# A change to a kernel

A Trainium2 kernel in raw Bass. Each change is traced through the code before it is run; then its result is given, and at the end why.

## The inputs

From the reference program:

~~~python
kernel_name = 'mk_gnn_ffn_d2_gnn_r32_12fd2e'
~~~

The reference program's inputs, by name, type and shape:

~~~text
x: float32 [3125, 256]
src: int32 [50000]
dst: int32 [50000]
L0_gnn_W1: float32 [256, 256]
L0_gnn_b1: float32 [256]
L0_gnn_W2: float32 [256, 256]
L0_gnn_b2: float32 [256]
L0_ffn_W_fx: float32 [256, 512]
L0_ffn_b_fx: float32 [512]
L0_ffn_W_x: float32 [256, 512]
L0_ffn_b_x: float32 [512]
L0_ffn_W_slice: float32 [64, 64]
L0_ffn_b_slice: float32 [64]
L0_ffn_W_q: float32 [64, 64]
L0_ffn_W_k: float32 [64, 64]
L0_ffn_W_v: float32 [64, 64]
L0_ffn_W_out: float32 [512, 256]
L0_ffn_b_out: float32 [256]
L0_ffn_temperature: float32 [1, 8, 1, 1]
L1_gnn_Wq: float32 [256, 256]
L1_gnn_bq: float32 [256]
L1_gnn_Wk: float32 [256, 256]
L1_gnn_bk: float32 [256]
L1_gnn_Wv: float32 [256, 256]
L1_gnn_bv: float32 [256]
L1_gnn_Wp: float32 [256, 256]
L1_gnn_bp: float32 [256]
L1_gnn_ln_g: float32 [256]
L1_gnn_ln_b: float32 [256]
L1_gnn_W1: float32 [1024, 256]
L1_gnn_b1: float32 [1024]
L1_gnn_W2: float32 [256, 1024]
L1_gnn_b2: float32 [256]
L1_ffn_router_w: float32 [32, 256]
L1_ffn_router_b: float32 [32]
L1_ffn_W1: float32 [32, 256, 64]
L1_ffn_b1: float32 [32, 64]
L1_ffn_W2: float32 [32, 64, 256]
L1_ffn_b2: float32 [32, 256]
~~~

## The kernel

This version passes the check below. Parts that the changes do not touch are left out, as marked.

~~~python
from contextlib import ExitStack
import numpy as np
import concourse.bass as bass
from concourse import mybir
F32 = mybir.dt.float32
BF16 = mybir.dt.bfloat16
I32 = mybir.dt.int32
U32 = mybir.dt.uint32
ALU = mybir.AluOpType
ACT = mybir.ActivationFunctionType
AX = mybir.AxisListType.X
P = 128
NODES = 3125
EDGES = 50000
C = 256
KC = C // P
TILES = -(-NODES // P)
ROWS = TILES * P
CHUNKS = -(-EDGES // P)
STEPS = CHUNKS + TILES - 1
STEP_UNROLL = 8
STEPS_RUN = -(-STEPS // STEP_UNROLL) * STEP_UNROLL
STEP_GROUPS = -(-(STEPS_RUN + 1) // P)
STEP_TABLE = STEP_GROUPS * P
ADD_LAG = 6
SPREAD_LAG = 2
PAD_DST = ROWS
U = 4
MEAN_CHUNKS = -(-CHUNKS // U) * U
SUMW = C + 1
H0, D0, G0 = 8, 64, 64
INNER = H0 * D0
H1, D1 = 8, 32
ACCW = C + H1
MLP = 4 * C
MC = MLP // P
EXPERTS, HID = 32, C // 4
EC = EXPERTS * HID // P
EPS = 1e-5
def early(t, n):
    return isinstance(t, int) and t < n
def pipeline(eng, count, unroll, stages, begin=None):
    depth = max(lag for lag, _ in stages)
    def turn(i, v):
        if begin is not None and v == 0:
            begin(i)
        for lag, body in stages:
            if isinstance(i, int) and not 0 <= i - lag < count:
                continue
            body(i - lag, (v - lag) % unroll)
    head = -(-(depth + unroll) // unroll)
    last = count // unroll
    for i in range(head * unroll):
        turn(i, i % unroll)
    with eng.Fori(head, last) as g:
        for v in range(unroll):
            turn(g * unroll + v, v)
    for i in range(last * unroll, count + depth):
        turn(i, i % unroll)
def landed(t, slot, unroll):
    return (t - slot) * (16 // unroll) + 16
class Chain:
    def __init__(self, eng, sem, start, length):
        self.eng, self.sem, self.start, self.length, self.n = eng, sem, start, length, 0
    def __call__(self, ins):
        ins.then_inc(self.sem, 1)
        self.n += 1
        assert self.n <= self.length
        self.eng.wait_ge(self.sem, self.start + self.n)
def chain(eng, sem, length, at=0):
    return lambda t: Chain(eng, sem, length * t + at, length)
WEIGHTS = ["l0_w1t", "l0_w2t", "l0_fx", "l0_slice_out", "l1_qt", "l1_kvt", "l1_pt", "l1_w1t", "l1_w2t",
           "router_t", "moe_w1", "moe_b1", "moe_w2", "moe_b2", "w_slice", "w_q", "w_k", "w_v", "b_fx_row",
           "l1_b1", "ln_g", "ln_b"]
BIASES = ["b1", "b2", "b_slice", "b_out", "bq", "bkv", "bp", "b2m", "router_b", "temperature"]
def layer_norm(dve, carry_waits, link, row, stats, mean_var, rstd, out, stats_ready, rstd_ready, count, out_ready):
    carry_waits(dve)
    link(dve.bn_stats(stats, row))
    carry_waits(dve)
    dve.bn_aggr(mean_var, stats).then_inc(stats_ready, 1)
    dve.wait_ge(stats_ready, count)
    dve.wait_ge(rstd_ready, count)
    dve.tensor_scalar(out, row, mean_var[:, 0:1], rstd, ALU.subtract, ALU.mult).then_inc(out_ready, 1)
def build(nc, a, out):
    with ExitStack() as ctx:
        def sem(name):
            return ctx.enter_context(nc.semaphore(name))
        def sb(name, shape, dt=F32):
            return ctx.enter_context(nc.sbuf_tensor(name, shape, dt))
        def dram(name, shape):
            return nc.dram_tensor(name, shape, F32, kind="Internal").ap()
        xn_dram = dram("xn_rows", (ROWS, C))
        kv_dram = dram("kv_rows", (ROWS, 2 * C))
        sums_dram = [dram(f"first_end_sums{u}", (ROWS + P, SUMW)) for u in range(U)]
        wt_dram = dram("slice_weights_t", (TILES, P, INNER))
        xn_rows = xn_dram.rearrange("(t p) c -> p t c", p=P)
        kv_rows = kv_dram.rearrange("(t p) c -> p t c", p=P)
        wt_rows = wt_dram.rearrange("t p n -> p t n")
        out_rows = out.rearrange("(t p) c -> p t c", p=P)
        s_fence = sem("fence")
        def carry_waits(eng):
            eng.sem_inc(s_fence, 1)
        def fence(eng, signal, value):
            eng.wait_ge(signal, value)
            carry_waits(eng)
        bank = [ctx.enter_context(nc.psum_tensor(f"bank{i}", [P, 512], F32)) for i in range(8)]
        x = sb("x", [P, TILES, C])
        acc = sb("acc", [P, TILES * ACCW])
        q_tab = sb("q_tab", [P, TILES * C])
        ident = sb("ident", [P, P])
        iota_row = sb("iota_row", [P, P])
        ones = sb("ones", [P, P])
        neg_half = sb("neg_half", [P, 1])
        valid = sb("valid", [P, TILES])
        src_step = sb("src_step", [P, STEP_TABLE])
        dst_step = sb("dst_step", [P, STEP_TABLE])
        acc_off = sb("acc_off", [1, STEP_TABLE + STEP_UNROLL], I32)
        q_off = sb("q_off", [1, STEP_TABLE + STEP_UNROLL], I32)
        w = {name: sb("w_" + name, list(a[name].shape)) for name in WEIGHTS}
        bias = {name: sb("b_" + name, [P, a[name].shape[1]]) for name in BIASES}
        slice_out = sb("slice_out", [P, INNER // P, C])
# ... lines 122 to 131 left out
        def normalize_stages(i):
# ... lines 133 to 136 left out
            def pool_stage(pool):
                def body(t, u):
                    fence(pool, stats_ready, base + t + 1)
                    pool.tensor_scalar(rs, mv[:, 1:2], EPS, None, ALU.add).then_inc(pool_chain, 1)
# ... lines 141 to 155 left out
        with ExitStack() as scope:
            def sc(name, shape, dt=F32):
                return scope.enter_context(nc.sbuf_tensor(name, shape, dt))
# ... lines 159 to 174 left out
            def _(sp):
# ... lines 176 to 179 left out
                for name in BIASES:
                    sp.dma_start(bias[name][:], a[name].broadcast_to((P, a[name].shape[1]))).then_inc(s_w, 16)
# ... lines 182 to 185 left out
            def _(pool):
                link = Chain(pool, s_pchain, 0, 2)
# ... lines 188 to 205 left out
            def _(dve):
                link = Chain(dve, s_dchain, 0, 8 + 3 * JR)
# ... lines 208 to 212 left out
                link(dve.tensor_scalar(tile_end[:], tile_no_i[:], float(P), float(P), ALU.mult, ALU.add))
# ... lines 214 to 221 left out
                link(dve.tensor_tensor(bound[:], bank[0][:, 0:TILES - 1], tile_no[:], ALU.add))
                for j in range(JR):
                    link(dve.tensor_scalar(passed[:], bound[:], step_no[:, j:j + 1], None, ALU.is_lt))
                    link(dve.tensor_reduce(step_tile[:, j:j + 1], passed[:], AX, ALU.add))
# ... lines 226 to 255 left out
        s_xn, s_xt, s_xtc = sem("a_xn_ready"), sem("a_xn_transposed"), sem("a_xnt_copied")
# ... lines 257 to 259 left out
        with ExitStack() as scope:
            def sc(name, shape, dt=F32):
                return scope.enter_context(nc.sbuf_tensor(name, shape, dt))
            xn = sc("a_xn", [P, 2, C])
            xnt = sc("a_xnt", [P, 2, C])
# ... lines 265 to 272 left out
            def _(sp):
                sp.dma_start(w_xt[:], a["w_xt"]).then_inc(s_wx, 16)
                sp.dma_start(b_x[:], a["b_x"]).then_inc(s_wx, 16)
                def store(t, u):
                    sp.wait_ge(s_xn, t + 1)
                    sp.dma_start(xn_rows[:, bass.ds(t, 1), :], xn[:, u:u + 1, :]).then_inc(s_store[u], 16)
                pipeline(sp, TILES, 2, [(0, store)])
# ... lines 280 to 282 left out
            def _(pool):
                pipeline(pool, TILES, 2, [(0, pool_norm(pool))])
            @block.vector
            def _(dve):
                link = Chain(dve, s_fchain, 0, 4)
                link(dve.tensor_scalar(inv_temp[:], bias["temperature"][:], 0.1, 5.0, ALU.max, ALU.min))
# ... lines 289 to 297 left out
                link(dve.tensor_tensor(b_logits[:].rearrange(per_head, h=H0), bank[2][:].rearrange(per_head, h=H0),
                                       bias["b_slice"][:].unsqueeze(1).broadcast_to((P, H0, G0)), ALU.add))
                dve.tensor_tensor(b_logits[:].rearrange(per_head, h=H0), b_logits[:].rearrange(per_head, h=H0),
                                  scale, ALU.mult).then_inc(s_fold, 1)
                dve.tensor_tensor(b1_mlp[:], bank[3][:, 0:MC], w["l1_b1"][:], ALU.add).then_inc(s_fold, 1)
# ... lines 303 to 305 left out
                link(dve.tensor_tensor(bias["b1"][:], bias["b1"][:], bias["b2"][:], ALU.add))
                dve.wait_ge(s_fold, 2 * KC + 2)
                def norm(t, u):
# ... lines 309 to 311 left out
                    link = Chain(dve, s_nchain, t, 1)
                    dve_norm(dve, link, x[:, bass.ds(t, 1), :].rearrange("p a c -> p (a c)"), xn[:, u, :], t, s_xn)
                def add(t, u):
                    dve.wait_ge(s_mm, t + 1)
                    row = x[:, bass.ds(t, 1), :].rearrange("p a c -> p (a c)")
                    link = Chain(dve, s_addchain, t, 1)
                    link(dve.tensor_tensor(row, row, bank[6 + u][:, 0:C], ALU.add))
                    dve.tensor_tensor(row, row, bias["b1"][:], ALU.add).then_inc(s_added, 1)
                pipeline(dve, TILES, 2, [(0, norm), (1, add)])
                dve.wait_ge(s_added, TILES)
            @block.scalar
            def _(act):
                def copy(t, u):
                    act.wait_ge(s_xt, t + 1)
                    if not early(t, 2):
                        act.wait_ge(s_mm, t - 1)
                    act.copy(xnt[:, u, :], bank[4 + u][:, 0:C]).then_inc(s_xtc, 1)
                pipeline(act, TILES, 2, [(0, copy)])
            @block.tensor
            def _(pe):
# ... lines 332 to 343 left out
                def turn_rows(t, u):
                    pe.wait_ge(s_xn, t + 1)
                    if not early(t, 2):
                        pe.wait_ge(s_xtc, t - 1)
                    for k in range(KC):
                        mm = pe.transpose(bank[4 + u][:, k * P:(k + 1) * P], xn[:, u, k * P:(k + 1) * P], ident[:])
                    mm.then_inc(s_xt, 1)
                def product(t, u):
# ... lines 352 to 354 left out
                    for k in range(KC):
                        mm = pe.matmul(bank[6 + u][:, 0:C], xnt[:, u, k * P:(k + 1) * P], w["l0_w1t"][:, k, :],
                                       start=(k == 0), stop=(k == KC - 1))
                    mm.then_inc(s_mm, 1)
                pipeline(pe, TILES, 2, [(0, turn_rows), (1, product)])
# ... lines 360 to 365 left out
        with ExitStack() as scope:
            def sc(name, shape, dt=F32):
                return scope.enter_context(nc.sbuf_tensor(name, shape, dt))
# ... lines 369 to 379 left out
            def _(sp):
# ... lines 381 to 390 left out
                pipeline(sp, MEAN_CHUNKS, U, [(0, load_first)])
            @block.scalar
            def _(act):
                act.wait_ge(s_cols, 32)
                def copy_total(c, u):
# ... lines 396 to 398 left out
                    act.copy(total[:, u, :], bank[u][:, 0:SUMW]).then_inc(s_total, 1)
                def fetch_index(c, u):
                    if not early(c, U):
                        act.wait_ge(s_land[u], landed(c, u, U) - 16)
                    act.copy(index[:, u:u + 1], second_cols[:, bass.ds(c, 1)]).then_inc(s_idx, 1)
                pipeline(act, MEAN_CHUNKS, U, [(0, fetch_index), (2, copy_total)])
            @block.gpsimd
            def _(pool):
# ... lines 407 to 420 left out
                def add(c, u):
# ... lines 422 to 425 left out
                    pool.indirect_dma_start(out=sums_dram[u], in_=total[:, u, :], in_offset=None,
                                            out_offset=bass.IndirectOffsetOnAxis(ap=target[:, u:u + 1], axis=0),
                                            compute_op=ALU.add).then_inc(s_add[u], 16)
                pipeline(pool, MEAN_CHUNKS, U, [(0, gather), (2, add)])
# ... lines 430 to 432 left out
            def _(dve):
# ... lines 434 to 438 left out
                def compare(c, u):
# ... lines 440 to 446 left out
                    link = Chain(dve, s_dup, 4 * c, 4)
# ... lines 448 to 451 left out
                    dve.tensor_tensor(target[:, u:u + 1], dup[:], own, ALU.add).then_inc(s_target, 1)
                pipeline(dve, MEAN_CHUNKS, U, [(0, compare)])
            @block.tensor
            def _(pe):
# ... lines 456 to 462 left out
                pipeline(pe, MEAN_CHUNKS, U, [(1, sum_equal)])
# ... lines 464 to 466 left out
        s_xn, s_xt, s_xtc = sem("b_xn_ready"), sem("b_xn_transposed"), sem("b_xnt_copied")
        s_log, s_shift, s_exp, s_wgt = sem("b_logits_ready"), sem("b_shifted"), sem("b_exp_ready"), sem("b_weights_ready")
        s_wsum, s_u, s_wt, s_wtc = sem("b_weights_summed"), sem("b_sliced"), sem("b_weights_transposed"), sem("b_wt_copied")
        s_c0, s_c1, s_c2, s_c3 = sem("b_mean_chain"), sem("b_norm_chain"), sem("b_shift_chain"), sem("b_weigh_chain")
# ... lines 471 to 474 left out
        with ExitStack() as scope:
            def sc(name, shape, dt=F32):
                return scope.enter_context(nc.sbuf_tensor(name, shape, dt))
            mean, meant = sc("b_mean", [P, 2, C]), sc("b_meant", [P, 2, C])
            xn, xnt = sc("b_xn", [P, 2, C]), sc("b_xnt", [P, 2, C])
# ... lines 480 to 487 left out
            def _(sp):
# ... lines 489 to 497 left out
                pipeline(sp, TILES, 2, [(0, load), (4, store)])
# ... lines 499 to 501 left out
            def _(pool):
                pool.memset(wsum[:], 0.0).then_inc(s_init, 1)
                pool.wait_ge(s_init, 1)
                def sum_weights(t, u):
# ... lines 506 to 508 left out
                    pool.tensor_tensor(wsum[:], wsum[:], soft_flat[:, u, :], ALU.add).then_inc(s_wsum, 1)
                pipeline(pool, TILES, 2, [(3, sum_weights), (1, pool_norm(pool))])
                pool.wait_ge(s_wsum, TILES)
            @block.vector
            def _(dve):
                def node_mean(t, u):
# ... lines 515 to 517 left out
                    link = Chain(dve, s_c0, 3 * t, 3)
                    link(dve.tensor_reduce(sums_of[:], sums[:, u, :, :].rearrange("p k w -> p w k"), AX, ALU.add))
# ... lines 520 to 523 left out
                def add_and_norm(t, u):
# ... lines 525 to 527 left out
                    link = Chain(dve, s_c1, 2 * t, 2)
                    row = x[:, bass.ds(t, 1), :].rearrange("p a c -> p (a c)")
                    link(dve.tensor_tensor(row, row, bank[1][:, 0:C], ALU.add))
                    dve_norm(dve, link, row, xn[:, u, :], t, s_xn)
                def shift(t, u):
# ... lines 533 to 536 left out
                    link = Chain(dve, s_c2, 2 * t, 2)
                    link(dve.tensor_tensor(soft_flat[:, u, :], bank[3][:], b_logits[:], ALU.add))
# ... lines 539 to 541 left out
                def weigh(t, u):
                    dve.wait_ge(s_exp, t + 1)
                    link = Chain(dve, s_c3, 3 * t, 3)
                    link(dve.tensor_reduce(hsum[:], soft[:, u, :, :], AX, ALU.add))
# ... lines 546 to 549 left out
                pipeline(dve, TILES, 2, [(3, weigh), (2, shift), (1, add_and_norm), (0, node_mean)])
            @block.scalar
            def _(act):
                def copy_wt(t, u):
# ... lines 554 to 556 left out
                    act.copy(wt[:, u, :], bank[7][:]).then_inc(s_wtc, 1)
# ... lines 558 to 560 left out
                def copy_xnt(t, u):
# ... lines 562 to 564 left out
                    act.copy(xnt[:, u, :], bank[2][:, 0:C]).then_inc(s_xtc, 1)
                def copy_meant(t, u):
# ... lines 567 to 569 left out
                    act.copy(meant[:, u, :], bank[0][:, 0:C]).then_inc(s_meantc, 1)
                pipeline(act, TILES, 2, [(3, copy_wt), (2, exponent), (1, copy_xnt), (0, copy_meant)])
            @block.tensor
            def _(pe):
                def slices(t, u):
                    pe.wait_ge(s_wgt, t + 1)
                    for m in range(INNER // P):
                        mm = pe.matmul(bank[5 + m // 2][:, (m % 2) * C:(m % 2 + 1) * C], soft_flat[:, u, m * P:(m + 1) * P],
                                       xn[:, u, :], start=(early(t, 1) and m % 2 == 0), stop=False, skip_group_check=True)
# ... lines 579 to 584 left out
                def logits(t, u):
# ... lines 586 to 588 left out
                    for k in range(KC):
                        mm = pe.matmul(bank[3][:], xnt[:, u, k * P:(k + 1) * P], w_logits[:, k, :],
                                       start=(k == 0), stop=(k == KC - 1))
                    mm.then_inc(s_log, 1)
                def project_mean(t, u):
                    pe.wait_ge(s_meantc, t + 1)
                    if not early(t, 1):
                        pe.wait_ge(s_xn, t)
# ... lines 597 to 600 left out
                def turn_xn(t, u):
                    pe.wait_ge(s_xn, t + 1)
                    if not early(t, 1):
                        pe.wait_ge(s_xtc, t)
                    for k in range(KC):
                        mm = pe.transpose(bank[2][:, k * P:(k + 1) * P], xn[:, u, k * P:(k + 1) * P], ident[:])
# ... lines 607 to 614 left out
                pipeline(pe, TILES, 2, [(3, slices), (2, logits), (1, project_mean), (1, turn_xn), (0, turn_mean)])
        s_cv, s_cp, s_ca = sem("c_vector_steps"), sem("c_tensor_steps"), sem("c_exp_ready")
        s_pack = sem("c_slice_out_packed")
        with ExitStack() as scope:
            def sc(name, shape, dt=F32):
                return scope.enter_context(nc.sbuf_tensor(name, shape, dt))
# ... lines 621 to 632 left out
            attended = acc[0:G0, H0 * C:2 * H0 * C].rearrange("p (h c) -> p h c", h=H0)
# ... lines 634 to 645 left out
            def _(dve):
                count = [0]
                def link(ins):
                    ins.then_inc(s_cv, 1)
                    count[0] += 1
                    dve.wait_ge(s_cv, count[0])
                dve.wait_ge(s_cp, T_NORM)
                link(dve.tensor_copy(norm[:], bank[0][:, 0:MI]))
                link(dve.tensor_scalar(share[:], norm[:], 1e-5, None, ALU.add))
# ... lines 655 to 675 left out
                link(dve.tensor_reduce(ssum[:], prob[:], AX, ALU.add))
# ... lines 677 to 683 left out
                for i in range(H0 // 2):
                    dve.wait_ge(s_cp, T_VOUT + 1 + i)
                    link(dve.tensor_copy(attended[:, 2 * i:2 * i + 2, :],
                                         bank[(5, 6, 7, 0)[i]][0:G0, :].rearrange("p (h c) -> p h c", h=2)))
                assert count[0] == C_LAST
# ... lines 689 to 735 left out
            def _(sp):
                sp.wait_ge(s_cv, C_LAST)
                pairs = attended.rearrange("p (m two) c -> p two m c", two=2)
# ... lines 739 to 742 left out
        s_o, s_xn, s_xt, s_xtc = sem("d_slices_ready"), sem("d_xn_ready"), sem("d_xn_transposed"), sem("d_xnt_copied")
        s_qkv, s_q, s_kv = sem("d_products_ready"), sem("d_queries_kept"), sem("d_kv_ready")
        s_c1, s_zero = sem("d_norm_chain"), sem("d_acc_zeroed")
        s_load = [sem(f"d_wt_landed{u}") for u in range(2)]
        s_store = [sem(f"d_kv_stored{u}") for u in range(2)]
        with ExitStack() as scope:
            def sc(name, shape, dt=F32):
                return scope.enter_context(nc.sbuf_tensor(name, shape, dt))
            wt = sc("d_wt", [P, 2, INNER])
            xn, xnt = sc("d_xn", [P, 2, C]), sc("d_xnt", [P, 2, C])
# ... lines 753 to 755 left out
            def _(sp):
# ... lines 757 to 760 left out
                pipeline(sp, TILES, 2, [(0, load)])
            @block.gpsimd
            def _(pool):
                pool.memset(acc[:], 0.0).then_inc(s_zero, 1)
                pipeline(pool, TILES, 2, [(0, pool_norm(pool))])
                pool.wait_ge(s_zero, 1)
            @block.vector
            def _(dve):
                def keep(t, u):
                    dve.wait_ge(s_qkv, t + 1)
                    dve.tensor_tensor(q_tab[:, bass.ds(t * C, C)], bank[4 + u][:, 0:C], bias["bq"][:], ALU.add
# ... lines 772 to 774 left out
                    dve.tensor_tensor(kv[:, u, :], bank[6 + u][:], bias["bkv"][:], ALU.add).then_inc(s_kv, 1)
                def add_and_norm(t, u):
# ... lines 777 to 779 left out
                    link = Chain(dve, s_c1, 3 * t, 3)
                    row = x[:, bass.ds(t, 1), :].rearrange("p a c -> p (a c)")
                    link(dve.tensor_tensor(row, row, bank[u][:, 0:C], ALU.add))
                    link(dve.tensor_tensor(row, row, bias["b_out"][:], ALU.add))
                    dve_norm(dve, link, row, xn[:, u, :], t, s_xn)
                pipeline(dve, TILES, 2, [(1, keep), (0, add_and_norm)])
                dve.wait_ge(s_q, TILES)
            @block.scalar
            def _(act):
                def copy_xnt(t, u):
# ... lines 790 to 792 left out
                    act.copy(xnt[:, u, :], bank[2 + u][:, 0:C]).then_inc(s_xtc, 1)
# ... lines 794 to 796 left out
                pipeline(act, TILES, 2, [(1, store), (0, copy_xnt)])
# ... lines 798 to 800 left out
            def _(pe):
                def project(t, u):
# ... lines 803 to 805 left out
                    for k in range(KC):
                        pe.matmul(bank[4 + u][:, 0:C], xnt[:, u, k * P:(k + 1) * P], w["l1_qt"][:, k, :],
                                  start=(k == 0), stop=(k == KC - 1))
                    for k in range(KC):
                        mm = pe.matmul(bank[6 + u][:], xnt[:, u, k * P:(k + 1) * P], w["l1_kvt"][:, k, :],
                                       start=(k == 0), stop=(k == KC - 1))
                    mm.then_inc(s_qkv, 1)
                def spread_slices(t, u):
                    pe.wait_ge(s_load[u], landed(t, u, 2))
                    if not early(t, 2):
                        pe.wait_ge(s_xn, t - 1)
# ... lines 817 to 820 left out
                def turn_xn(t, u):
                    pe.wait_ge(s_xn, t + 1)
                    if not early(t, 2):
                        pe.wait_ge(s_xtc, t - 1)
                    for k in range(KC):
                        mm = pe.transpose(bank[2 + u][:, k * P:(k + 1) * P], xn[:, u, k * P:(k + 1) * P], ident[:])
                    mm.then_inc(s_xt, 1)
                pipeline(pe, TILES, 2, [(1, project), (0, spread_slices), (0, turn_xn)])
# ... lines 829 to 833 left out
        with ExitStack() as scope:
            def sc(name, shape, dt=F32):
                return scope.enter_context(nc.sbuf_tensor(name, shape, dt))
# ... lines 837 to 847 left out
            def _(pool):
# ... lines 849 to 855 left out
                pipeline(pool, STEPS_RUN, E, [(0, gather)])
            @block.scalar
            def _(act):
# ... lines 859 to 863 left out
                def copy_onehot_t(s, u):
# ... lines 865 to 867 left out
                    act.copy(onehot_t[:, u % M, :], bank[u % 2][:, 0:P]).then_inc(s_ohc, 1)
                def fetch_index(s, u):
                    if not early(s, E):
                        fence(act, s_land[u], landed(s, u, E) - 16)
                    act.copy(index[:, u:u + 1], src_step[:, bass.ds(s, 1)]).then_inc(s_idx, 1)
                pipeline(act, STEPS_RUN, E, [(0, fetch_index), (3, exponent), (1, copy_onehot_t)])
            @block.vector
            def _(dve):
                heads = "p (h d) -> p h d"
                offsets = []
                def load_offsets(i):
                    offsets[:] = nc.values_load_multi_w_load_instructions(
                        acc_off[0:1, bass.ds(i, E)], engines=(mybir.EngineType.DVE,), min_val=0,
                        max_val=(TILES - 1) * ACCW)[1]
                def make_onehot(s, u):
                    if not early(s, E):
                        dve.wait_ge(s_sum, s - (E - 1))
                    dve.tensor_scalar(onehot[:, u, :], iota_row[:], dst_step[:, bass.ds(s, 1)], None,
                                      ALU.is_equal).then_inc(s_oh, 1)
                def product(s, u):
                    dve.wait_ge(s_qe, s + 1)
                    dve.wait_ge(s_land[u], landed(s, u, E))
                    dve.scalar_tensor_tensor(out=prod[:, u % 2, :], in0=bank[2 + u % 2][:, 0:C], scalar=float(D1) ** -0.5,
                                             in1=kv[:, u, 0:C], op0=ALU.mult, op1=ALU.mult).then_inc(s_prod, 1)
                def scores(s, u):
                    dve.wait_ge(s_prod, s + 1)
                    dve.tensor_reduce(score[:, u % M, :], prod[:, u % 2, :].rearrange(heads, h=H1), AX, ALU.add
                                      ).then_inc(s_c, 1)
                def clip(s, u):
                    dve.wait_ge(s_c, s + 1)
                    dve.tensor_scalar(score[:, u % M, :], score[:, u % M, :], 10.0, -10.0, ALU.min, ALU.max
                                      ).then_inc(s_clip, 1)
                def message(s, u):
                    dve.wait_ge(s_exp, s + 1)
                    dve.tensor_tensor(msg[:, u % M, 0:C].rearrange(heads, h=H1), kv[:, u, C:2 * C].rearrange(heads, h=H1),
                                      msg[:, u % M, C:ACCW].unsqueeze(2).broadcast_to((P, H1, D1)), ALU.mult
                                      ).then_inc(s_msg, 1)
                def accumulate(s, u):
                    dve.wait_ge(s_sum, s + 1)
                    if not early(s, 1):
                        dve.wait_ge(s_acc, s)
                    row = acc[:, bass.ds(offsets[(u + ADD_LAG) % E], ACCW)]
                    dve.tensor_tensor(row, row, bank[4 + u % 2][:, 0:ACCW], ALU.add).then_inc(s_acc, 1)
                pipeline(dve, STEPS_RUN, E, [(3, product), (4, message), (3, scores), (0, make_onehot), (3, clip),
                                             (ADD_LAG, accumulate)], load_offsets)
                dve.wait_ge(s_acc, STEPS_RUN)
            @block.tensor
            def _(pe):
                offsets = []
                def load_offsets(i):
                    offsets[:] = nc.values_load_multi_w_load_instructions(
                        q_off[0:1, bass.ds(i, E)], engines=(mybir.EngineType.PE,), min_val=0, max_val=(TILES - 1) * C)[1]
                def turn_onehot(s, u):
                    pe.wait_ge(s_oh, s + 1)
                    if not early(s, 2):
                        pe.wait_ge(s_ohc, s - 1)
                    pe.transpose(bank[u % 2][:, 0:P], onehot[:, u, :], ident[:]).then_inc(s_oht, 1)
                def spread_queries(s, u):
                    pe.wait_ge(s_ohc, s + 1)
                    if not early(s, 2):
                        pe.wait_ge(s_prod, s - 1)
                    pe.matmul(bank[2 + u % 2][:, 0:C], onehot_t[:, u % M, :],
                              q_tab[:, bass.ds(offsets[(u + SPREAD_LAG) % E], C)], start=True, stop=True
                              ).then_inc(s_qe, 1)
                def sum_messages(s, u):
                    pe.wait_ge(s_msg, s + 1)
                    if not early(s, 2):
                        pe.wait_ge(s_acc, s - 1)
                    pe.matmul(bank[4 + u % 2][:, 0:ACCW], onehot[:, u, :], msg[:, u % M, :], start=True, stop=True
                              ).then_inc(s_sum, 1)
                pipeline(pe, STEPS_RUN, E, [(5, sum_messages), (SPREAD_LAG, spread_queries), (1, turn_onehot)],
                         load_offsets)
        pool_norm1, dve_norm1 = normalize_stages(0)
        pool_norm2, dve_norm2 = normalize_stages(1)
        pool_norm3, dve_norm3 = normalize_stages(2)
        s_wv, s_wvt, s_wvtc, s_y = sem("f_attended_ready"), sem("f_attended_transposed"), sem("f_attended_t_copied"), sem("f_y_ready")
        s_feat, s_hn, s_hnt, s_hntc = sem("f_features_ready"), sem("f_hn_ready"), sem("f_hn_transposed"), sem("f_hnt_copied")
        s_hid, s_gelu, s_down = sem("f_hidden_ready"), sem("f_gelu_ready"), sem("f_down_ready")
        s_xn, s_xnt, s_xntc = sem("g_xn_ready"), sem("g_xn_transposed"), sem("g_xnt_copied")
        s_route, s_pick, s_pickt, s_picktc = sem("g_router_ready"), sem("g_pick_ready"), sem("g_pick_transposed"), sem("g_pick_t_copied")
        s_eh, s_relu, s_eo = sem("g_expert_hidden_ready"), sem("g_relu_ready"), sem("g_expert_out_ready")
        s_done, s_pre = sem("g_rows_done"), sem("g_constants_ready")
        s_c0, s_c1, s_c3, s_c4, s_c6 = sem("f_attended_chain"), sem("f_y_chain"), sem("f_down_chain"), sem("g_route_chain"), sem("g_out_chain")
        s_n0, s_n1, s_n3 = sem("f_feature_norm_chain"), sem("f_hn_chain"), sem("g_xn_chain")
        s_store = [sem(f"g_rows_stored{u}") for u in range(2)]
        with ExitStack() as scope:
# ... lines 954 to 960 stand in the diff
            e_hidden = units[:, 2 * MC:2 * (MC + EC), :].rearrange("p (u m) n -> p u m n", u=2)
            xn, xnt = sc("g_xn", [P, 2, C]), sc("g_xnt", [P, 2, C])
            logit, is_max, rank, best = (sc("g_" + n, [P, k]) for n, k in (("logit", EXPERTS), ("is_max", EXPERTS),
                                                                          ("rank", EXPERTS), ("best", 1)))
            pick = sc("g_pick", [P, 2, EXPERTS])
            pick_t, pick_tb = sc("g_pick_t", [EXPERTS, 2, P]), sc("g_pick_tb", [EXPERTS, 2, P], BF16)
            res = sc("g_res", [P, 2, C])
            block = scope.enter_context(nc.Block())
            QC = 4
            EQ = EC // QC
            @block.sync
            def _(sp):
                def store(t, u):
                    sp.wait_ge(s_done, t + 1)
                    sp.dma_start(out_rows[:, bass.ds(t, 1), :], res[:, u:u + 1, :]).then_inc(s_store[u], 16)
                pipeline(sp, TILES, 2, [(0, store)])
                for u in range(2):
# ... lines 978 to 984 stand in the diff
                def row_of(t):
                    return x[:, bass.ds(t, 1), :].rearrange("p a c -> p (a c)")
                def attended(t, u):
                    if not early(t, 2):
                        dve.wait_ge(s_wvt, t - 1)
                    link = Chain(dve, s_c0, 2 * t, 2)
                    link(dve.tensor_scalar(inv_den[:], acc[:, bass.ds(t * ACCW + C, H1)], 1e-30, None, ALU.max))
                    link(dve.reciprocal(inv_den[:], inv_den[:]))
                    dve.tensor_tensor(wv[:, u, :].rearrange(heads, h=H1),
                                      acc[:, bass.ds(t * ACCW, C)].rearrange(heads, h=H1),
                                      inv_den[:].unsqueeze(2).broadcast_to((P, H1, D1)), ALU.mult).then_inc(s_wv, 1)
                    dve_norm1(dve, Chain(dve, s_n0, t, 1), row_of(t), feat[:, u, :], t, s_feat)
# ... lines 997 to 1013 stand in the diff
                    dve_norm3(dve, Chain(dve, s_n3, t, 1), row_of(t), xn[:, u, :], t, s_xn)
                def route(t, u):
                    dve.wait_ge(s_route, t + 1)
                    if not early(t, 2):
                        dve.wait_ge(s_pickt, t - 1)
                    link = Chain(dve, s_c4, 5 * t, 5)
                    link(dve.tensor_tensor(logit[:], bank[1][:, C:C + EXPERTS], bias["router_b"][:], ALU.add))
                    link(dve.tensor_reduce(best[:], logit[:], AX, ALU.max))
                    link(dve.tensor_scalar(is_max[:], logit[:], best[:], None, ALU.is_equal))
                    link(dve.tensor_tensor(rank[:], is_max[:], countdown[:], ALU.mult))
                    link(dve.tensor_reduce(best[:], rank[:], AX, ALU.max))
                    dve.tensor_scalar(pick[:, u, :], countdown[:], best[:], None, ALU.is_equal).then_inc(s_pick, 1)
                def finish(t, u):
                    dve.wait_ge(s_eo, t + 1)
                    if not early(t, 2):
                        dve.wait_ge(s_store[u], landed(t, u, 2) - 16)
                    dve.scalar_tensor_tensor(out=res[:, u, :], in0=bank[3][:, 0:C], scalar=0.0, in1=row_of(t),
                                             op0=ALU.max, op1=ALU.add).then_inc(s_done, 1)
# ... lines 1032 to 1038 stand in the diff
                def relu(t, u):
                    for q in range(EQ):
                        act.wait_ge(s_eh, t * EQ + q + 1)
                        if q == 0 and not early(t, 2):
                            act.wait_ge(s_eo, t - 1)
                        for i in range(QC):
                            m = q * QC + i
                            ins = act.activation(e_hidden[:, u, m, :], bank[6 + q % 2][:, i * P:(i + 1) * P], ACT.Relu,
                                                 bias=w["moe_b1"][:, m:m + 1])
                        ins.then_inc(s_relu, 1)
                def copy_pick_t(t, u):
                    act.wait_ge(s_pickt, t + 1)
                    if not early(t, 2):
                        act.wait_ge(s_eo, t - 1)
                    act.copy(pick_t[:, u, :], bank[1][0:EXPERTS, C + P:C + 2 * P]).then_inc(s_picktc, 1)
                    act.copy(pick_tb[:, u, :], bank[1][0:EXPERTS, C + P:C + 2 * P]).then_inc(s_picktc, 1)
                def copy_xnt(t, u):
# ... lines 1056 to 1062 stand in the diff
                        act.wait_ge(s_down, t - 1)
                    for m in range(MC):
                        ins = act.activation(hidden[:, u, m, :], bank[4 + m // 4][:, (m % 4) * P:(m % 4 + 1) * P], ACT.Gelu,
                                             bias=b1_mlp[:, m:m + 1])
                    ins.then_inc(s_gelu, 1)
                def copy_hnt(t, u):
                    act.wait_ge(s_hnt, t + 1)
                    if not early(t, 2):
                        act.wait_ge(s_hid, t - 1)
                    act.copy(hnt[:, u, :], bank[0][:, 0:C]).then_inc(s_hntc, 1)
                def copy_wvt(t, u):
                    act.wait_ge(s_wvt, t + 1)
# ... lines 1075 to 1081 stand in the diff
                    for k in range(KC):
# ... lines 1083 to 1091 stand in the diff
                        pe.matmul(bank[3][:, 0:C], e_hidden[:, u, m, :], w["moe_w2"][:, m, :], start=(m == 0), stop=False)
                    pe.matmul(bank[3][:, 0:C], pick_t[:, u, :], w["moe_b2"][:], start=False, stop=True).then_inc(s_eo, 1)
                def experts_hidden(t, u):
                    pe.wait_ge(s_picktc, 2 * t + 2)
                    for m in range(EC):
                        q = m // QC
                        if m % QC == 0 and not early(t * EQ + q, 2):
                            pe.wait_ge(s_relu, t * EQ + q - 1)
                        cols, target = slice(m * P, (m + 1) * P), bank[6 + q % 2][:, (m % QC) * P:(m % QC + 1) * P]
                        for k in range(KC):
                            pe.matmul(target, w["moe_w1"][:, k, cols], xnt[:, u, k * P:(k + 1) * P], start=(k == 0), stop=False)
                        mm = pe.matmul(target, moe_mask[:, cols], pick_tb[:, u, :], start=False, stop=True)
                        if m % QC == QC - 1:
# ... lines 1105 to 1110 stand in the diff
                    mm.then_inc(s_route, 1)
                def turn_pick(t, u):
                    pe.wait_ge(s_pick, t + 1)
# ... lines 1114 to 1132 stand in the diff
                        pe.wait_ge(s_gelu, t)
                    for m in range(MC):
                        for k in range(KC):
                            mm = pe.matmul(bank[4 + m // 4][:, (m % 4) * P:(m % 4 + 1) * P],
                                           w["l1_w1t"][:, k, m * P:(m + 1) * P], hnt[:, u, k * P:(k + 1) * P],
# ... lines 1138 to 1160 stand in the diff
    import concourse.bacc as bacc
    from concourse.bass_utils import run_bass_kernel_spmd
    g = {k: np.asarray(v) for k, v in inputs.items()}
    def by_channel(m):
        return m.reshape(-1, P, m.shape[1]).transpose(1, 0, 2)
    pad = STEP_TABLE * P - EDGES
    src = np.pad(g["src"].astype(np.int32), (0, pad)).reshape(STEP_TABLE, P)
    dst = np.pad(g["dst"].astype(np.int32), (0, pad), constant_values=PAD_DST).reshape(STEP_TABLE, P)
    pad = MEAN_CHUNKS * P - EDGES
    first = np.pad(g["src"].astype(np.int32), (0, pad), constant_values=ROWS).reshape(MEAN_CHUNKS, P)
    second = np.pad(g["dst"].astype(np.int32), (0, pad)).reshape(MEAN_CHUNKS, P)
    moe_w1 = g["L1_ffn_W1"].transpose(1, 0, 2).reshape(C, EXPERTS * HID)
    mask = np.where(np.arange(EXPERTS * HID)[None] // HID == np.arange(EXPERTS)[:, None], 0.0, -1e30)
    arrays = {
        "x": np.pad(g["x"], ((0, ROWS - NODES), (0, 0))),
        "edge_rows": np.concatenate([src, dst], axis=1),
        "first_rows": first, "first_cols": first.T, "second_cols": second.T,
        "l0_w1t": by_channel(g["L0_gnn_W1"].T), "l0_w2t": by_channel(g["L0_gnn_W2"].T),
        "l0_fx": by_channel(g["L0_ffn_W_fx"]),
        "w_xt": g["L0_ffn_W_x"].T.reshape(H0, D0, C).transpose(1, 0, 2),
        "b_x": g["L0_ffn_b_x"].reshape(H0, D0).T,
        "w_slice": g["L0_ffn_W_slice"], "w_q": g["L0_ffn_W_q"], "w_k": g["L0_ffn_W_k"], "w_v": g["L0_ffn_W_v"],
        "b_fx_row": g["L0_ffn_b_fx"][None],
        "l0_slice_out": g["L0_ffn_W_out"].reshape(H0, D0, C).transpose(1, 0, 2),
        "l1_qt": by_channel(g["L1_gnn_Wq"].T),
        "l1_kvt": by_channel(np.concatenate([g["L1_gnn_Wk"].T, g["L1_gnn_Wv"].T], axis=1)),
        "l1_pt": by_channel(g["L1_gnn_Wp"].T),
        "l1_w1t": by_channel(g["L1_gnn_W1"].T), "l1_w2t": by_channel(g["L1_gnn_W2"].T),
        "l1_b1": g["L1_gnn_b1"].reshape(MC, P).T,
        "ln_g": g["L1_gnn_ln_g"].reshape(KC, P).T, "ln_b": g["L1_gnn_ln_b"].reshape(KC, P).T,
        "router_t": by_channel(g["L1_ffn_router_w"].T),
        "moe_w1": by_channel(moe_w1), "moe_b1": g["L1_ffn_b1"].reshape(EC, P).T,
        "moe_w2": by_channel(g["L1_ffn_W2"].reshape(EXPERTS * HID, C)), "moe_b2": g["L1_ffn_b2"],
        "moe_mask": mask.astype(ml_dtypes.bfloat16),
        "b1": g["L0_gnn_b1"][None], "b2": g["L0_gnn_b2"][None], "b_slice": g["L0_ffn_b_slice"][None],
        "b_out": g["L0_ffn_b_out"][None], "bq": g["L1_gnn_bq"][None],
        "bkv": np.concatenate([g["L1_gnn_bk"], g["L1_gnn_bv"]])[None],
        "bp": g["L1_gnn_bp"][None], "b2m": g["L1_gnn_b2"][None], "router_b": g["L1_ffn_router_b"][None],
        "temperature": g["L0_ffn_temperature"].reshape(1, H0),
    }
    arrays = {k: np.ascontiguousarray(v) for k, v in arrays.items()}
    nc = bacc.Bacc("TRN2", target_bir_lowering=False, num_devices=1)
    aps = {k: nc.dram_tensor("in_" + k, v.shape, mybir.dt.from_np(v.dtype), kind="ExternalInput").ap()
           for k, v in arrays.items()}
    out = nc.dram_tensor("out_rows", OUT_SHAPE, F32, kind="ExternalOutput").ap()
    build(nc, aps, out)
    r = run_bass_kernel_spmd(nc, [{"in_" + k: v for k, v in arrays.items()}], core_ids=[0])
    return r.results[0]["out_rows"][:NODES]
~~~

## The check

Each version is built for the chip and then run in the instruction-level simulator with its race detector on. The run must end, and the outputs must be finite and agree with the reference within bounds. A version can fail by a data race, a semaphore race, a deadlock, NaN or inf, wrong values, a read of memory that it has not written, or a refusal by the build. The simulator fills memory that was never written with NaN and refuses most reads of bytes that still belong to an earlier tile.

## Change 1, to the kernel above

~~~diff
--- before.py
+++ after.py
@@ -954,7 +954,8 @@
             def sc(name, shape, dt=F32):
                 return scope.enter_context(nc.sbuf_tensor(name, shape, dt))
             inv_den = sc("f_inv_den", [P, H1])
-            wv, wvt, feat, y = (sc("f_" + n, [P, 2, C]) for n in ("wv", "wvt", "feat", "y"))
+            wv, wvt, feat = (sc("f_" + n, [P, 2, C]) for n in ("wv", "wvt", "feat"))
+            y = sc("f_y", [P, C])
             hn, hnt = sc("f_hn", [P, 2, C]), sc("f_hnt", [P, 2, C])
             units = q_tab[:].rearrange("p (m n) -> p m n", n=P)
             hidden = units[:, 0:2 * MC, :].rearrange("p (u m) n -> p u m n", u=2)
@@ -978,7 +979,7 @@
                     sp.wait_ge(s_store[u], 16 * len(range(u, TILES, 2)))
             @block.gpsimd
             def _(pool):
-                pipeline(pool, TILES, 2, [(3, pool_norm3(pool)), (1, pool_norm2(pool)), (0, pool_norm1(pool))])
+                pipeline(pool, TILES, 2, [(5, pool_norm3(pool)), (2, pool_norm2(pool)), (0, pool_norm1(pool))])
             @block.vector
             def _(dve):
                 heads = "p (h d) -> p h d"
@@ -997,17 +998,17 @@
                 def y_and_norm(t, u):
                     dve.wait_ge(s_y, t + 1)
                     dve.wait_ge(s_feat, t + 1)
-                    link = Chain(dve, s_c1, 2 * t, 2)
-                    link(dve.tensor_tensor(y[:, u, :], bank[2][:, 0:C], feat[:, u, :], ALU.add))
-                    link(dve.tensor_tensor(y[:, u, :], y[:, u, :], bias["bp"][:], ALU.add))
+                    link = Chain(dve, s_c1, 3 * t, 3)
+                    link(dve.tensor_tensor(y[:], bank[2][:, 0:C], feat[:, u, :], ALU.add))
+                    link(dve.tensor_tensor(y[:], y[:], bias["bp"][:], ALU.add))
+                    link(dve.tensor_tensor(row_of(t), row_of(t), y[:], ALU.add))
                     if not early(t, 2):
                         dve.wait_ge(s_hnt, t - 1)
-                    dve_norm2(dve, Chain(dve, s_n1, t, 1), y[:, u, :], hn[:, u, :], t, s_hn)
+                    dve_norm2(dve, Chain(dve, s_n1, t, 1), y[:], hn[:, u, :], t, s_hn)
                 def down_and_norm(t, u):
                     dve.wait_ge(s_down, t + 1)
-                    link = Chain(dve, s_c3, 3 * t, 3)
+                    link = Chain(dve, s_c3, 2 * t, 2)
                     link(dve.tensor_tensor(row_of(t), row_of(t), bank[3][:, 0:C], ALU.add))
-                    link(dve.tensor_tensor(row_of(t), row_of(t), y[:, u, :], ALU.add))
                     link(dve.tensor_tensor(row_of(t), row_of(t), bias["b2m"][:], ALU.add))
                     if not early(t, 2):
                         dve.wait_ge(s_xnt, t - 1)
@@ -1032,7 +1033,7 @@
                 dve.tensor_scalar(countdown[:], iota_row[:, 0:EXPERTS], -1.0, float(EXPERTS), ALU.mult, ALU.add
                                   ).then_inc(s_pre, 1)
                 dve.wait_ge(s_pre, 1)
-                pipeline(dve, TILES, 2, [(6, finish), (4, route), (3, down_and_norm), (1, y_and_norm), (0, attended)])
+                pipeline(dve, TILES, 2, [(9, finish), (7, route), (5, down_and_norm), (2, y_and_norm), (0, attended)])
                 dve.wait_ge(s_done, TILES)
             @block.scalar
             def _(act):
@@ -1056,7 +1057,7 @@
                     act.wait_ge(s_xnt, t + 1)
                     if not early(t, 2):
                         act.wait_ge(s_eh, (t - 1) * EQ)
-                    act.copy(xnt[:, u, :], bank[1][:, 0:C]).then_inc(s_xntc, 1)
+                    act.copy(xnt[:, u, :], bank[0][:, 0:C]).then_inc(s_xntc, 1)
                 def gelu(t, u):
                     act.wait_ge(s_hid, t + 1)
                     if not early(t, 2):
@@ -1075,7 +1076,7 @@
                     if not early(t, 2):
                         act.wait_ge(s_y, t - 1)
                     act.copy(wvt[:, u, :], bank[2][:, 0:C]).then_inc(s_wvtc, 1)
-                pipeline(act, TILES, 2, [(5, relu), (4, copy_pick_t), (3, copy_xnt), (2, gelu), (1, copy_hnt), (0, copy_wvt)])
+                pipeline(act, TILES, 2, [(8, copy_pick_t), (8, relu), (1, copy_wvt), (6, copy_xnt), (4, gelu), (3, copy_hnt)])
             @block.tensor
             def _(pe):
                 def turn(t, rows, target, done):
@@ -1083,9 +1084,7 @@
                         mm = pe.transpose(target[:, k * P:(k + 1) * P], rows[:, k * P:(k + 1) * P], ident[:])
                     mm.then_inc(done, 1)
                 def experts_out(t, u):
-                    if not early(t, 1):
-                        pe.wait_ge(s_done, t)
-                    pe.wait_ge(s_xn, min(t + 3, TILES) if isinstance(t, int) else t + 3)
+                    pe.wait_ge(s_xn, min(t + 4, TILES) if isinstance(t, int) else t + 4)
                     for m in range(EC):
                         if m % QC == 0:
                             pe.wait_ge(s_relu, t * EQ + m // QC + 1)
@@ -1105,6 +1104,8 @@
                             mm.then_inc(s_eh, 1)
                 def router(t, u):
                     pe.wait_ge(s_xntc, t + 1)
+                    if not early(t, 1):
+                        pe.wait_ge(s_picktc, 2 * t)
                     for k in range(KC):
                         mm = pe.matmul(bank[1][:, C:C + EXPERTS], xnt[:, u, k * P:(k + 1) * P], w["router_t"][:, k, :],
                                        start=(k == 0), stop=(k == KC - 1))
@@ -1114,19 +1115,18 @@
                     pe.transpose(bank[1][0:EXPERTS, C + P:C + 2 * P], pick[:, u, :], ident[:]).then_inc(s_pickt, 1)
                 def down(t, u):
                     pe.wait_ge(s_gelu, t + 1)
-                    if not early(t, 1):
+                    if not early(t, 4):
+                        pe.wait_ge(s_done, t - 3)
+                    elif not early(t, 1):
                         pe.wait_ge(s_xn, t)
-                    if not early(t, 3):
-                        pe.wait_ge(s_done, t - 2)
                     for m in range(MC):
                         mm = pe.matmul(bank[3][:, 0:C], hidden[:, u, m, :], w["l1_w2t"][:, m, :],
                                        start=(m == 0), stop=(m == MC - 1))
                     mm.then_inc(s_down, 1)
                 def turn_xn(t, u):
                     pe.wait_ge(s_xn, t + 1)
-                    if not early(t, 1):
-                        pe.wait_ge(s_picktc, 2 * t)
-                    turn(t, xn[:, u, :], bank[1][:, 0:C], s_xnt)
+                    pe.wait_ge(s_hntc, min(t + 3, TILES) if isinstance(t, int) else t + 3)
+                    turn(t, xn[:, u, :], bank[0][:, 0:C], s_xnt)
                 def up(t, u):
                     pe.wait_ge(s_hntc, t + 1)
                     if not early(t, 1):
@@ -1138,23 +1138,27 @@
                                            start=(k == 0), stop=(k == KC - 1))
                     mm.then_inc(s_hid, 1)
                 def attention_out(t, u):
-                    pe.wait_ge(s_wvtc, t + 1)
+                    pe.wait_ge(s_wvtc, min(t + 2, TILES) if isinstance(t, int) else t + 2)
                     for k in range(KC):
                         mm = pe.matmul(bank[2][:, 0:C], wvt[:, u, k * P:(k + 1) * P], w["l1_pt"][:, k, :],
                                        start=(k == 0), stop=(k == KC - 1))
                     mm.then_inc(s_y, 1)
                 def turn_hn(t, u):
                     pe.wait_ge(s_hn, t + 1)
-                    if not early(t, 1):
+                    if not early(t, 3):
+                        pe.wait_ge(s_xntc, t - 2)
+                    elif not early(t, 1):
                         pe.wait_ge(s_hntc, t)
                     turn(t, hn[:, u, :], bank[0][:, 0:C], s_hnt)
                 def turn_wv(t, u):
                     pe.wait_ge(s_wv, t + 1)
-                    if not early(t, 1):
-                        pe.wait_ge(s_hn, t)
+                    if not early(t, 2):
+                        pe.wait_ge(s_hn, t - 1)
+                    elif t == 1:
+                        pe.wait_ge(s_wvtc, 1)
                     turn(t, wv[:, u, :], bank[2][:, 0:C], s_wvt)
-                pipeline(pe, TILES, 2, [(6, experts_out), (5, experts_hidden), (4, router), (4, turn_pick), (3, down), (3, turn_xn),
-                                        (2, up), (1, attention_out), (1, turn_hn), (0, turn_wv)])
+                pipeline(pe, TILES, 2, [(6, turn_xn), (8, turn_pick), (9, experts_out), (8, experts_hidden),
+                                        (7, router), (1, turn_wv), (5, down), (4, up), (3, turn_hn), (2, attention_out)])
 OUT_SHAPE = (ROWS, C)
 def kernel(**inputs):
     import ml_dtypes
~~~

### Trace

Step 1. The diff, hunk by hunk.
- `y` shrinks from [P, 2, C] to [P, C]. Only VectorE uses it.
- GpSimd lags go from 3/1/0 to 5/2/0.
- `y_and_norm` gains a third chained add of `y` into `row_of(t)`. `down_and_norm` loses that add, and its chain length becomes 2.
- VectorE lags become finish 9, route 7, down_and_norm 5, y_and_norm 2, attended 0.
- `copy_xnt` reads bank 0 instead of bank 1. ScalarE order becomes copy_pick_t 8, relu 8, copy_wvt 1, copy_xnt 6, gelu 4, copy_hnt 3.
- `experts_out` loses its `s_done` wait, and its `s_xn` wait becomes t+4.
- `router` gains a `s_picktc` wait.
- `down` gets new `s_done`/`s_xn` waits.
- `turn_xn` moves to bank 0 and waits on `s_hntc`.
- `attention_out`, `turn_hn` and `turn_wv` get new waits.
- TensorE order becomes turn_xn 6, turn_pick 8, experts_out 9, experts_hidden 8, router 7, turn_wv 1, down 5, up 4, turn_hn 3, attention_out 2.

Step 2. Loop shape. TILES is 25. For depth 9 the head is 6, so i = 0..11 is unrolled, the loop covers 12..23, and 24..33 is unrolled. In the loop t is not an int, so `early` is False; `down` then has t ≥ 7 and `turn_hn` has t ≥ 9, so the steady waits are the right branch. `t == 1` is tested only behind `early(t, 2)`. The `min` caps are not needed in the loop: `experts_out` reaches t = 14, `turn_xn` 17, `attention_out` 21.

Step 3. `y` and chains. `y_and_norm(t)` makes three links with start 3t, and `down_and_norm` two with start 2t; both match. All uses of `y` are on VectorE and linked but for the norm's last read, and the chain waits that VectorE passes before the next tile's write cover that one. The row is read by norm1 at step t, then receives y at step t+2 and the down product at t+5. The sum's terms are unchanged. `feat` slot u is read at step i by `y_and_norm(i-2)` before `attended(i)` rewrites it. This closes.

Step 4. Can the engines deadlock? At step i, TensorE `turn_xn(i-6)` needs `s_hntc` ≥ i-3, which is `copy_hnt(i-4)` from ScalarE step i-1, fed by `turn_hn(i-4)` of TensorE step i-1. `router(i-7)` needs `copy_pick_t(i-8)`, the first ScalarE item of step i, fed by `turn_pick(i-8)` earlier in the same TensorE step. `turn_hn(i-3)` needs `copy_xnt(i-6)`, which itself waits for `experts_hidden(i-8)`, already issued. `attention_out(i-2)` needs `copy_wvt(i-1)`, after `turn_wv(i-1)`. `down(i-5)` needs `finish(i-9)`, fed by `experts_out(i-9)` earlier. No cycle appears.

Step 5. Bank 1. `router(t)` waits for both copies of tile t-1, and follows `turn_pick(t-1)`, which waited for `route(t-1)`. `turn_pick(t)` waits for `s_pick` t+1, so the router columns have been read. Ordered throughout, the tail included.

Step 6. Bank 2. In a middle trip `turn_wv(t)` waits `s_hn` ≥ t-1, so the product of t-2 has been read; `attention_out(t)` waits for `copy_wvt(t+1)`. At t = 0 and 1, `s_wvtc` ≥ 1 covers it. In the tail, i = 26, there is no `turn_wv`, and `attention_out(24)` finds `s_wvtc` ≥ 25 already met. Does anything order `y_and_norm(23)`'s read? `turn_hn(23)` comes just before it and waits `s_hn` ≥ 24. Closed.

Step 7. Bank 0, middle trip i = 12. `turn_xn(6)` waits `s_hntc` ≥ 9, so `copy_hnt(8)` is done; `turn_hn(9)` waits `s_xntc` ≥ 7, so `copy_xnt(6)` is done. The two writers alternate, each waiting for the other's reader. First trip i = 6: `turn_xn(0)` waits 3, and `turn_hn(3)` waits `s_xntc` ≥ 1. Good.

Step 8. Bank 0, tail: what if one writer has stopped? The last `turn_hn` is t = 24 at i = 27. At i = 28 `turn_xn(22)` writes bank 0, and `copy_xnt(22)` on ScalarE reads it. At i = 29 the first TensorE item is `turn_xn(23)`, with `pe.wait_ge(s_xn, 24)` and `pe.wait_ge(s_hntc, 25)`. Neither counts `copy_xnt(22)`, which raises `s_xntc` to 23. The rest of TensorE step 28: `turn_pick(20)`, `experts_out(19)`, `experts_hidden(20)`, `router(21)` with `s_xntc` ≥ 22 only, `down(23)` with `s_gelu` ≥ 24 (ScalarE step 27), `up(24)` with `s_hntc` ≥ 25. `s_relu` counts there reach at most tile 20's second group, and relu(20) precedes `copy_xnt(22)` in ScalarE order. `s_xn` = 24 comes from `down_and_norm(23)`, fed by `down(23)` and the norm stages, none of which needs `copy_xnt(22)`. `router(22)`, the waiter for `s_xntc` ≥ 23, stands after `turn_xn(23)`. So TensorE may overwrite bank 0 columns 0:256 while ScalarE is still to read tile 22's transpose. The slot is not doubled: both tiles use `bank[0][:, 0:C]`. The PSUM page warns that a TensorE write and a ScalarE read on one bank and quadrant must be kept apart by semaphores. `turn_xn(24)` at i = 30 has the same gap against `copy_xnt(23)`: `router(22)` at i = 29 proved only `s_xntc` ≥ 23.

Step 9. Bank 3. In the steady state `experts_out(i-9)` waits `s_xn` ≥ i-5 (`down_and_norm(i-6)` has read), and `down(i-5)` waits `s_done` ≥ i-8 (`finish(i-9)` has read). The last `down` is at i = 29, so later trips have no `s_done` wait. `experts_out(22)` and `experts_out(23)` follow `turn_pick(23)` and `turn_pick(24)`, whose `s_pick` counts come from routes issued after `finish(21)` and `finish(22)` on VectorE's FIFO queue. At i = 33 there is no `turn_pick`: `experts_out(24)` waits `s_xn` ≥ 25, long met, and `s_relu` ≥ 97 onward. `relu(24)` depends on `experts_hidden(24)` and `s_eo` ≥ 23, not on `finish(23)`. `finish(23)` may still wait on a store or be reading bank 3. The removed `pe.wait_ge(s_done, t)` was the line that ordered this pair; a second unordered pair stands.

Step 10. Remaining slots. `xn` waits `s_xnt` ≥ t-1, `hn` waits `s_hnt`, `xnt` waits `s_eh` for t-2 (its router came earlier), `pick_t` waits `s_eo`. New operands are legal: ScalarE reads fp32 PSUM, and TensorE transposes into PSUM. Space shrinks.

Step 11. Weighing. The steady state holds, but the drain leaves handovers of two banks without a wait: bank 0 between `copy_xnt(22)` and `turn_xn(23)`, met first, and between `copy_xnt(23)` and `turn_xn(24)`, then bank 3 between `finish(23)` and `experts_out(24)`. Real timing may keep the values right, but a race detector that looks for an ordering should report a data race. No hang, build refusal or unwritten read was found. The forecast is a data race on PSUM.

Verdict before the run: it fails with a data race (chance of passing: 8 in 100).

### Result

The version failed with a data race.

~~~text
PsumBankConflict: PSUM bank conflict (core 0): PE WRITE(bank0) and the earlier Activation READ(bank0) both use PSUM bank 0, partitions 0-31, and nothing orders them: the earlier instruction is Activation instruction #2851 and engine PE is only synchronized with Activation instructions through #2842.
Prior Instruction I-6551 : ACT TensorCopy wait:S[g_expert_hidden_ready]>=84 out=[dt.float32@g_xnt_set:[[512, 128], [1, 256]]] in=[dt.float32@bank0_set:[[512, 128], [1, 256]]]  update:S[g_xnt_copied]++1
Current Instruction I-8234 :  PE Matmult wait:S[f_hnt_copied]>=25 out=[dt.float32@bank0_set:[[512, 128], [1, 128]]] in=[dt.float32@ident_set:[[128, 128], [1, 128]], dt.float32@g_xn_set+256:[[512, 128], [1, 128]]] start_tensor_calc=True stop_tensor_calc=True is_transpose=True tile_size=(128, 128) tile_position=(0, 0) 
~~~

## Trying a fix

Step 8 found it: 84 = 21 · `EQ` with `EQ` = 4 marks Activation #2851 as `copy_xnt(22)`; `s_hntc` ≥ 25 with `g_xn_set+256` marks the PE write as `turn_xn(23)`. The repair supplies its missing wait, and step 9's for `experts_out(24)`.

~~~diff
--- before.py
+++ after.py
@@ -1086,4 +1086,6 @@
                 def experts_out(t, u):
                     pe.wait_ge(s_xn, min(t + 4, TILES) if isinstance(t, int) else t + 4)
+                    if isinstance(t, int) and t + 3 >= TILES:
+                        pe.wait_ge(s_done, t)
                     for m in range(EC):
                         if m % QC == 0:
@@ -1127,4 +1129,6 @@
                     pe.wait_ge(s_xn, t + 1)
                     pe.wait_ge(s_hntc, min(t + 3, TILES) if isinstance(t, int) else t + 3)
+                    if isinstance(t, int) and t + 2 >= TILES:
+                        pe.wait_ge(s_xntc, t)
                     turn(t, xn[:, u, :], bank[0][:, 0:C], s_xnt)
                 def up(t, u):
~~~

`turn_xn(23)` and `turn_xn(24)` now wait for the preceding `copy_xnt`, and `experts_out` of tiles 22 to 24 for the preceding `finish`. Earlier tiles get the same order from `turn_hn` and `down`. Each awaited increment comes from work of the step before, so no cycle arises, and no space is added. The remaining risk is an unordered pair in a left-out line; banks 1 and 2 hold when recounted. Chance of passing: 90 in 100.

The patched version passed the check.

The run passes with both hunks together, so neither is proven alone, and the patched version was not run on a chip. The patch cures the bank 0 gap and, by the code, the bank 3 gap of step 9. Its `s_done` waits at tiles 22 and 23 repeat an order that `turn_pick` already gives. It gives up only the unordered drain writes; the loop keeps the change's waits. No further place to mend shows.

## Why change 1 failed

The deciding rule is the Trainium skill's PSUM page: a TensorE write and a ScalarE or VectorE access of one bank and quadrant need a semaphore, because the hardware neither arbitrates nor stalls. A chip is therefore exposed to `PSUM_COLLISION` or an overwritten transpose; whether the timing meets is not run.

Before the change `turn_xn` used bank 1 with `pe.wait_ge(s_picktc, 2 * t)`, which implied the earlier `copy_xnt` through `router`.

The trace in hindsight. Step 8 decided it, with the right pair and tiles.

The message fits step 8: `experts_hidden(20)` waits up to 80 + 3 - 1 = 82, which is tile 20's second group, and the eight activations of the last two groups lie between #2842 and #2851.

In step 6, "At t = 0 and 1, `s_wvtc` ≥ 1 covers it" holds only for tile 1; tile 0 has no such wait and no unread product to overwrite.

Step 9's second fault stands in the failing code, though the message does not show it and no run tested it alone. The patched version lacks it, since `experts_out(24)` there waits for `s_done` ≥ 24. Step 8's clause about the norm stages rests in part on left-out lines of `normalize_stages`; the message bears out its result.

To carry over. When two pipeline stages share a PSUM bank and each waits only for the other's reader, trace the drain trips after one writer has run out, and check that the remaining writer is ordered, by its own wait or through others, after its own previous tile's reader.
